# A change to a kernel

A Trainium2 kernel in Tile. Each change is traced through the code before it is run; then its result is given, and at the end why.

## The inputs

The reference program's inputs, by name, type and shape:

~~~text
x: float32 [8, 256, 256]
ctx_768: float32 [8, 120, 192]
L0_attn_in_proj_weight: float32 [768, 256]
L0_attn_in_proj_bias: float32 [768]
L0_attn_out_proj_weight: float32 [256, 256]
L0_attn_out_proj_bias: float32 [256]
L0_xattn_Wq: float32 [256, 256]
L0_xattn_bq: float32 [256]
L0_xattn_Wk: float32 [192, 256]
L0_xattn_bk: float32 [256]
L0_xattn_Wv: float32 [192, 256]
L0_xattn_bv: float32 [256]
L0_ffn_gate_w: float32 [256, 8]
L0_ffn_w1: float32 [8, 256, 1024]
L0_ffn_b1: float32 [8, 1024]
L0_ffn_w2: float32 [8, 1024, 256]
L0_ffn_b2: float32 [8, 256]
L1_attn_qw: float32 [256, 256]
L1_attn_kw: float32 [256, 256]
L1_attn_vw: float32 [256, 256]
L1_attn_ow: float32 [256, 256]
L1_xattn_w_q: float32 [256, 256]
L1_xattn_b_q: float32 [256]
L1_xattn_w_k: float32 [192, 256]
L1_xattn_b_k: float32 [256]
L1_xattn_w_v: float32 [192, 256]
L1_xattn_b_v: float32 [256]
L1_xattn_w_o: float32 [256, 256]
L1_xattn_b_o: float32 [256]
L1_ffn_gate_w: float32 [32, 256]
L1_ffn_w_gate_up: float32 [32, 256, 256]
L1_ffn_w_down: float32 [32, 128, 256]
L1_ffn_shared_w_gate_up: float32 [256, 256]
L1_ffn_shared_w_down: float32 [128, 256]
L2_attn_Wq: float32 [256, 256]
L2_attn_bq: float32 [256]
L2_attn_Wkd: float32 [256, 128]
L2_attn_bkd: float32 [128]
L2_attn_Wku: float32 [64, 512]
L2_attn_bku: float32 [512]
L2_attn_Wo: float32 [256, 256]
L2_attn_bo: float32 [256]
L2_xattn_W_d2v: float32 [256, 192]
L2_xattn_b_d2v: float32 [256]
L2_xattn_W_img: float32 [256, 256]
L2_xattn_b_img: float32 [256]
L2_xattn_W_txt: float32 [256, 256]
L2_xattn_b_txt: float32 [256]
L2_xattn_W_att0: float32 [128, 256]
L2_xattn_b_att0: float32 [128]
L2_xattn_W_att1: float32 [128, 256]
L2_xattn_b_att1: float32 [128]
L2_xattn_W_f1: float32 [1024, 512]
L2_xattn_b_f1: float32 [1024]
L2_xattn_W_f2: float32 [256, 1024]
L2_xattn_b_f2: float32 [256]
L2_ffn_Wq: float32 [512, 256]
L2_ffn_keys: float32 [4, 128, 2, 64]
L2_ffn_down_embed: float32 [4096, 256]
L2_ffn_up_embed: float32 [4096, 256]
L2_ffn_Wg: float32 [1024, 256]
L2_ffn_Wu: float32 [1024, 256]
L2_ffn_Wd: float32 [256, 1024]
L3_attn_in_proj_w: float32 [256, 512]
L3_attn_in_proj_b: float32 [512]
L3_attn_conv_w: float32 [256, 1, 3]
L3_attn_conv_b: float32 [256]
L3_attn_logit_a: float32 [256]
L3_attn_ssm_b: float32 [256]
L3_attn_ssm_c: float32 [256]
L3_attn_ssm_d: float32 [256]
L3_attn_out_proj_w: float32 [256, 256]
L3_attn_out_proj_b: float32 [256]
L3_attn_ln_w: float32 [256]
L3_attn_ln_b: float32 [256]
L3_xattn_Wq: float32 [256, 512]
L3_xattn_Wk: float32 [192, 512]
L3_xattn_Wv: float32 [192, 512]
L3_xattn_Wo: float32 [512, 256]
L3_xattn_bo: float32 [256]
L3_ffn_w1: float32 [256, 1024]
L3_ffn_b1: float32 [1024]
L3_ffn_w2: float32 [1024, 256]
L3_ffn_b2: float32 [256]
~~~

## The kernel

This version passes the check below. Parts that the changes do not touch are left out, as marked.

~~~python
import math
from contextlib import ExitStack
from itertools import chain
import numpy as np
import concourse.bass as bass
import concourse.tile as tile
from concourse import bass_isa, mybir
from concourse.masks import make_identity
F32 = mybir.dt.float32
BF16 = mybir.dt.bfloat16
I32 = mybir.dt.int32
U32 = mybir.dt.uint32
AF = mybir.ActivationFunctionType
ALU = mybir.AluOpType
AX = mybir.AxisListType
PSUM = bass.MemoryType.PSUM
P = 128
B, S, D = 8, 256, 256
NT = B * S // P
NTOK = B * S
# ... lines 21 to 33 left out
class Net:
    def __init__(self, ctx: ExitStack, tc: tile.TileContext, ins, out):
        self.tc, self.nc, self.ins, self.out = tc, tc.nc, ins, out
        nc = self.nc
        self.const = ctx.enter_context(tc.tile_pool(name="const", bufs=1))
# ... lines 39 to 41 left out
        self.ident = self.const.tile([P, P], F32, name="ident")
        make_identity(nc, self.ident)
        self.ones = self.const.tile([1, P], F32, name="ones")
        nc.gpsimd.memset(self.ones, 1.0)
        self.X = self.const.tile([P, NT, D], F32, name="X")
        self.xT = self.const.tile([P, 2, NTOK], F32, name="xT")
        self.xT4 = self.xT.rearrange("p c (t n) -> p c t n", n=P)
        for b in range(B):
            nc.sync.dma_start(
                self.X[:, 2 * b : 2 * b + 2, :],
# ... lines 52 to 55 left out
        self.consts = self.const.tile([P, ins["consts"].shape[1]], F32, name="consts")
        nc.scalar.dma_start(self.consts, ins["consts"])
        self.earlier = self.const.tile([P, P], BF16, name="earlier")
        nc.vector.tensor_copy(self.earlier, self.cst("earlier"))
        self.causal = self.const.tile([P, P], BF16, name="causal")
        nc.vector.tensor_scalar(self.causal, self.cst("later"), -1e30, None, ALU.mult)
        self.later_k = self.const.tile([P, P], BF16, name="later_k")
        nc.vector.tensor_scalar(self.later_k, self.cst("sooner"), -1e30, None, ALU.mult)
        self.other = self.const.tile([P, P], BF16, name="other")
        nc.vector.tensor_scalar(self.other, self.cst("other"), -1e30, None, ALU.mult)
        self.ident_bf = self.const.tile([P, P], BF16, name="ident_bf")
        nc.vector.tensor_copy(self.ident_bf, self.ident)
        self.ones_bf = self.const.tile([P, P], BF16, name="ones_bf")
        nc.gpsimd.memset(self.ones_bf, 1.0)
        self.ctxT = self.const.tile([P, 2, NCTX], F32, name="ctxT")
        nc.scalar.dma_start(self.ctxT, ins["ctxT"].rearrange("p (c n) -> p c n", c=2))
        self.gate1 = self.const.tile([P, 2, 32], F32, name="gate1")
        nc.scalar.dma_start(self.gate1, ins["l1f_gate"].rearrange("p (c n) -> p c n", c=2))
        self.avg = self.const.tile([P, 2, B], F32, name="avg")
        self.w_scale = self.const.tile([P, len(L2X)], F32, name="w_scale")
        self.half = self.const.tile([P, 2], F32, name="half")
        nc.gpsimd.memset(self.half, -0.5)
# ... lines 78 to 83 stand in the diff
    def col(self, name):
        o, n = LAYOUT.cols[name]
        return self.cols[:, o : o + n]
    def cst(self, name):
        o, n = LAYOUT.consts[name]
        return self.consts[:, o : o + n]
    def load(self, *specs, rows=(), flat=None, spare=0):
        self.wset ^= 1
        srcs = [self.ins[name] for name, _ in specs]
        brow = [LAYOUT.rows[name] for name in rows]
        total = sum(src.shape[1] for src in srcs) + sum(n for _, n in brow) + spare
        whole = self.wpool.tile([P, total], F32, name=f"w{self.wset}")
        out, o = [], 0
        for (name, kc), src in zip(specs, srcs):
# ... lines 98 to 101 left out
        for at, n in brow:
            self.nc.sync.dma_start(whole[0:1, o : o + n], self.ins["rows"][:, at : at + n])
            out.append(whole[0:1, o : o + n])
            o += n
        if spare:
            out.append(whole[:, o:])
        return (out, whole) if flat else out
    def mm(self, out, pairs, bias=None, m=P):
        last = len(pairs) - 1
        for n, (lhsT, rhs) in enumerate(pairs):
            self.nc.tensor.matmul(out, lhsT=lhsT, rhs=rhs, start=n == 0, stop=n == last and bias is None)
# ... lines 113 to 142 left out
    def transpose_into_xT(self, i0, step):
        nc = self.nc
        pt = self.ps_t.tile([P, 2, 2, P], F32, name="pt")
        for c in range(2):
            for j in range(2):
                nc.tensor.transpose(pt[:, c, j, :], self.X[:, i0 + j * step, c * P : (c + 1) * P], self.ident)
        nc.scalar.copy(self.xT4[:, :, i0 : i0 + step + 1 : step, :], pt)
    def finish(self, i0, step, z, last=False):
        self.finish_x(i0, step, z, last)
        if not last:
            self.transpose_into_xT(i0, step)
    def finish_x(self, i0, step, z, last=False):
        nc = self.nc
        mv, r = self.norm_stats(z, 2)
        for j in range(2):
            i = i0 + j * step
            nc.vector.tensor_scalar(
                self.X[:, i, :], z[:, j, :], mv[:, j, 0:1], r[:, j : j + 1], ALU.subtract, ALU.mult
            )
            if last:
                nc.sync.dma_start(self.out[i // 2, (i % 2) * P : (i % 2 + 1) * P, :], self.X[:, i, :])
    def start(self):
        nc = self.nc
        xg = self.xT.rearrange("p c (g n) -> p c g n", n=P)
        for b in range(B):
            pt = self.ps_t.tile([P, 2, 2, P], F32, name="pt")
            for c in range(2):
                for j in range(2):
                    nc.tensor.transpose(pt[:, c, j, :], self.X[:, 2 * b + j, c * P : (c + 1) * P], self.ident)
            src = pt.rearrange("p c j (a g) -> p c g (j a)", g=16)
            for c in range(2):
                (nc.vector.tensor_copy if c else nc.scalar.copy)(xg[:, c, :, 16 * b : 16 * b + 16], src[:, c])
    def load_l0_attn(self):
        return self.load(*((f"l0a_w{n}", 2) for n in "qkvo"), rows=("l0a_bv", "l0a_bout"))
    def l0_attn(self, w):
        nc = self.nc
        wq, wk, wv, wo, bv, bo = w
        rows = [slice(32 * r, 32 * r + 32) for r in range(4)]
        of = [slice(0, P), slice(P, 2 * P)]
        xs = self.xT.rearrange("p c (g n) -> p c g n", n=P)
        with ExitStack() as ctx:
            work, low, vps = self.attn16_pools(ctx, "a0", P, 2)
            pool = ctx.enter_context(self.tc.tile_pool(name="a0a", bufs=1))
            aT = pool.tile([P, 2, NTOK], F32, name="aT")
            bv, bo = self.everywhere(bv, work, "bv"), self.everywhere(bo, work, "bo")
            groups = aT.rearrange("p c (n g) -> p c g n", g=16)
            other = self.other.unsqueeze(1).to_broadcast([P, 4, P])
            q, k = {}, {}
            def pair(t):
                src = xs[:, :, 2 * t : 2 * t + 4, :]
                qv, kv = (work.tile([P, 2, 2, 512], F32, name=name) for name in ("qv", "kv"))
                self.project16(qv, wq, src, self.col("l0a_bq"), 512, "q")
                self.project16(kv, wk, src, self.col("l0a_bk"), 512, "k")
                for n in range(4):
                    pv = self.bank([P, 512])[:, :D]
                    self.mm(pv, [(src[:, c, n, :], wv[:, c, :]) for c in range(2)])
                    self.values16(vps[t // 2 % 2][:, n // 2, n % 2, :], pv, P, bv)
                for n in range(2):
                    q[t + n], k[t + n] = (v[:, :, :, n * S : (n + 1) * S] for v in (qv, kv))
            def largest(t, j):
                low5 = low[t % 2][:, j].rearrange("p m (r u w) -> p r m u w", u=2, w=16)
                self.four_banks(
                    [P, 4, P],
                    (lambda sc: sc, other),
                    lambda r: [
                        (2 * m + u, q[t][rows[r], u, m, of[j]], k[t][rows[r], u, m, of[j]])
                        for m in range(2) for u in range(2)
                    ],
                    lambda r, sc: nc.vector.tensor_reduce(low5[:, r, :, :, 0], sc, AX.X, ALU.max, negate=True),
                )
            def exps(t, m):
                e = work.tile([P, 4, 2, 2, P], F32, name="e0")
                self.four_banks(
                    [P, 4, P],
                    (lambda sc: sc, other),
                    lambda r: [
                        (2 * u + j, k[t][rows[r], u, m, of[j]], q[t][rows[r], u, m, of[j]])
# ... lines 220 to 238 left out
            def project_out(b):
# ... lines 240 to 242 left out
                po = self.bank([P, 2, D])
# ... lines 244 to 268 left out
    def project_T(self, dst, w, src, n, ps, bias=None, scale=1.0):
# ... lines 270 to 272 left out
        for m in range(dst.shape[1]):
            for o in range(0, n, 512):
                e = min(o + 512, n)
                pp = ps.tile([P, 512], F32, name="pp")
# ... lines 277 to 287 left out
    def l0_xattn(self, w):
        nc, tc = self.nc, self.tc
        wq, wk, wv, bv = w
        with (
            tc.tile_pool(name="x0", bufs=1) as pool,
            tc.tile_pool(name="x0w", bufs=3) as work,
            tc.tile_pool(name="x0p", bufs=2, space=PSUM) as ps,
# ... lines 295 to 301 left out
                pv = ps.tile([P, 512], F32, name="pp")
# ... lines 303 to 328 left out
                    pa = ps.tile([P, 512], F32, name="pp")
# ... lines 330 to 335 left out
        work = ctx.enter_context(tc.tile_pool(name=name + "w", bufs=2))
# ... lines 337 to 381 left out
    def largest16(self, qv, kv, low, sizes, causal):
        nc = self.nc
        rows = [slice(32 * r, 32 * r + 32) for r in range(4)]
        later = self.causal.unsqueeze(1)
# ... lines 386 to 422 left out
    def exps16(self, qv, kv, sizes, causal, work):
        nc = self.nc
        rows = [slice(32 * r, 32 * r + 32) for r in range(4)]
        later = self.later_k.unsqueeze(1)
# ... lines 427 to 448 left out
    def divided16(self, out, av, work, parts=1):
# ... lines 450 to 460 left out
        both = work.tile([P, 2 * P], F32, name="sides")
# ... lines 462 to 465 left out
    def sums16(self, b, e, vps, sizes, wo, bo, work, then=None):
        nc = self.nc
        last = len(sizes) - 1
# ... lines 469 to 486 left out
        def project_out():
            z = work.tile([P, 2, D], F32, name="z")
            po = self.bank([P, 2, D])
# ... lines 490 to 498 left out
    def attention16(self, project, low, vps, sizes, causal, wo, bo, work, then=None):
# ... lines 500 to 509 left out
        before = []
        for b in range(B):
# ... lines 512 to 514 left out
            here, e = self.exps16(q[b], k[b], sizes, causal, work)
# ... lines 516 to 531 left out
    def project16(self, dst, w, src, bias, n, kind):
# ... lines 533 to 538 left out
        for u in range(2):
            for m in range(2):
                own = self.cst(f"{kind}own{u}")
# ... lines 542 to 545 left out
                        both = self.tmp.tile([P, 1], F32, name="both")
# ... lines 547 to 549 left out
                    both = self.tmp.tile([P, 1], F32, name="both")
# ... lines 551 to 562 left out
    def l1_xattn(self, w):
        nc = self.nc
        wq, wk, wv, wo, bv, bo = w
        with ExitStack() as ctx:
            work, low, vps = self.attn16_pools(ctx, "x1", SC, 1)
            bv, bo = self.everywhere(bv, work, "bv"), self.everywhere(bo, work, "bo")
# ... lines 569 to 582 left out
            def choose(b):
                xd = self.xd1[1 + b * S : 1 + (b + 1) * S, :].rearrange("(t p) d -> p t d", p=P)
# ... lines 585 to 602 left out
                    total = self.w_sums[:, j : j + 1] if not a else work.tile([P, 1], F32, name="more")
# ... lines 604 to 613 left out
    def l2_attn(self, w):
        nc = self.nc
        wq, wkd, wku, wo, bku, bo = w
        with ExitStack() as ctx:
            work, low, vps = self.attn16_pools(ctx, "a2", P, 2)
            bku, bo = self.everywhere(bku, work, "bku"), self.everywhere(bo, work, "bo")
# ... lines 620 to 637 left out
    def l1_attn(self, w):
        nc = self.nc
        wq, wqs, wk, wks, wv, wo = w
        turn = self.consts[:, LAYOUT.consts["cos"][0] : LAYOUT.consts["sin"][0] + S]
        turn = turn.rearrange("p (c s) -> p c s", c=2).unsqueeze(2).to_broadcast([P, 2, 2, S])
        with ExitStack() as ctx:
            work, low, vps = self.attn16_pools(ctx, "a1", P, 2)
            def project(b, vp):
                xs = self.xT[:, :, b * S : (b + 2) * S]
                qv, kv = (work.tile([P, 2, 2, 512], F32, name=name) for name in ("qv", "kv"))
                for m in range(2):
                    for dst, ws, kind in ((kv, (wk, wks), "k"), (qv, (wq, wqs), "q")):
                        t = work.tile([P, 2, 2, S], F32, name="turned")
# ... lines 651 to 656 left out
                        for u in range(2):
                            nc.scalar.activation(
                                dst[:, u, m, :], t[:, 0], AF.Identity,
                                scale=self.cst(f"{kind}own{u}"),
# ... lines 661 to 691 left out
        before = pool.tile([P, NT + 1, E], BF16, name="before")
# ... lines 693 to 710 left out
    def in_dram(self, pool, dram):
        nc = self.nc
        xd = dram.tile([NTOK + 1, D], F32, name="xd")
# ... lines 714 to 721 left out
    def takers(self, place, group, K, pool, work, ps, keep):
# ... lines 723 to 728 left out
        own = pool.tile([P, NT, K, 2, n], BF16, name="own")
# ... lines 730 to 738 left out
                at = work.tile([P, places], BF16, name="at")
# ... lines 740 to 752 left out
    def gather_rows(self, out, table, index, rows=None):
        self.nc.gpsimd.indirect_dma_start(
            out=out,
            out_offset=None,
            in_=table,
            in_offset=bass.IndirectOffsetOnAxis(ap=index, axis=0),
            **({} if rows is None else dict(bounds_check=rows - 1, oob_is_err=False)),
        )
# ... lines 761 to 772 left out
    def l0_ffn(self, w):
        nc, tc = self.nc, self.tc
        (gate,) = w
        E, FC = 8, 8
        NB = NT + E - 1
        with (
            tc.tile_pool(name="f0", bufs=1) as pool,
            tc.tile_pool(name="f0w", bufs=3) as work,
            tc.tile_pool(name="f0d", bufs=1, space=bass.MemoryType.DRAM) as dram,
        ):
            with tc.tile_pool(name="f0r", bufs=1, space=PSUM) as ps:
# ... lines 784 to 804 left out
            xd = self.in_dram(pool, dram)
# ... lines 806 to 820 left out
            with tc.tile_pool(name="f0t", bufs=1, space=PSUM) as ps:
# ... lines 822 to 833 left out
            turns = [n // 2 + n % 2 * first for n in range(NB)]
            same = pool.tile([P, NB], F32, name="same")
# ... lines 836 to 843 left out
            with tc.tile_pool(name="f0p", bufs=2, space=PSUM) as ps:
                for turn, n in enumerate(turns):
# ... lines 846 to 853 left out
                    hT = work.tile([P, FC, P], F32, name="hT")
# ... lines 855 to 863 left out
                    py = ps.tile([P, D], F32, name="py")
# ... lines 865 to 885 left out
    def route1(self, E, K, C, gw, slot, pool, work, ps, keep):
# ... lines 887 to 902 left out
        before = pool.tile([P, NT + 1, E], BF16, name="before")
        nc.vector.memset(before[:, 0, :], 0.0)
        own = pool.tile([P, K, 2, NT, E], BF16, name="own")
# ... lines 906 to 934 left out
                at = work.tile([P, C], BF16, name="at", bufs=4)
# ... lines 936 to 961 left out
        nc.vector.tensor_tensor(gw, best[:, :, :K], best[:, :, 0:1].to_broadcast([P, NT, K]), ALU.subtract)
        nc.scalar.activation(gw, gw, AF.Exp)
        total = pool.tile([P, NT], F32, name="total")
        nc.vector.tensor_reduce(total, gw, AX.X, ALU.add)
        nc.vector.reciprocal(total, total)
        nc.vector.tensor_tensor(gw, gw, total.unsqueeze(2).to_broadcast([P, NT, K]), ALU.mult)
        return take.rearrange("p n b -> p (n b)")
    def l1_ffn(self, w):
        nc, tc = self.nc, self.tc
        E, K, C = 32, 4, 256
        DROP = E * C
        with (
            tc.tile_pool(name="f1", bufs=1) as keep,
            tc.tile_pool(name="f1w", bufs=3) as work,
            tc.tile_pool(name="f1d", bufs=1, space=bass.MemoryType.DRAM) as dram,
            ExitStack() as ctx,
        ):
# ... lines 979 to 983 left out
            slot = keep.tile([P, NT, K], U32, name="slot")
            xd = self.xd1
            nc.gpsimd.partition_all_reduce(self.w_scale, self.w_sums[:, : len(L2X)], P, bass_isa.ReduceOp.add)
            with (
                tc.tile_pool(name="f1q", bufs=1) as pool,
                tc.tile_pool(name="f1r", bufs=1, space=PSUM) as ps,
# ... lines 990 to 992 left out
            yd = dram.tile([DROP + 1, D], F32, name="yd")
# ... lines 994 to 996 left out
            with tc.tile_pool(name="f1p", bufs=2, space=PSUM) as ps:
                shT = pool.tile([P, NTOK], F32, name="shT")
                for o in range(0, NTOK, 256):
# ... lines 1000 to 1006 left out
                for e in range(E):
# ... lines 1008 to 1010 left out
                    wd = we[:, 2 * D :]
                    xeT = [self.gathered_T(xd, take[:, 2 * e + n : 2 * e + n + 1], work) for n in range(2)]
# ... lines 1013 to 1019 left out
                    hT = work.tile([P, 256], F32, name="hT")
                    self.silu_mul(hT, ph[:, 0, :], ph[:, 1, :], [P, 256], work)
                    py = ps.tile([P, 2, D], F32, name="py")
                    for n in range(2):
                        self.mm(py[:, n, :], [(hT[:, n * P : (n + 1) * P], wd)])
# ... lines 1025 to 1027 left out
                with tc.tile_pool(name="x2a", bufs=2, space=PSUM) as ps2:
                    self.prepare_l2_xattn(pool, ps2)
                for i in range(0, NT, 2):
                    z = work.tile([P, 2, D], F32, name="z")
                    for j in range(2):
                        t = i + j
                        po = ps.tile([P, 2, D], F32, name="py")
                        self.mm(po[:, 0, :], [(shT[:, t * P : (t + 1) * P], sd)])
                        acc = work.tile([P, D], F32, name="acc")
                        nc.vector.tensor_tensor(acc, po[:, 0, :], self.X[:, t, :], ALU.add)
                        for k in range(K):
                            y = work.tile([P, D], F32, name="yg", bufs=6)
                            self.gather_rows(y, yd, slot[:, t, k : k + 1])
# ... lines 1041 to 1045 left out
    def product_keys(self, qT, keys, work, ps):
        nc = self.nc
        H, K = 4, 8
        top = work.tile([P, 2, H, K], F32, name="top")
        top_i = work.tile([P, 2, H, K], U32, name="top_i")
        for half in range(2):
            r = slice(64 * half, 64 * half + 64)
            psim = ps.tile([P, 4, P], F32, name="pp")
# ... lines 1054 to 1056 left out
            nc.scalar.copy(sim, psim)
# ... lines 1058 to 1061 left out
            yield
        pairs = work.tile([P, H, K, K], F32, name="pairs", bufs=1)
        nc.vector.tensor_tensor(
            pairs,
            top[:, 0].unsqueeze(3).to_broadcast([P, H, K, K]),
            top[:, 1].unsqueeze(2).to_broadcast([P, H, K, K]),
            ALU.add,
        )
        best = work.tile([P, H, K], F32, name="best")
        best_i = work.tile([P, H, K], U32, name="best_i")
        for h in range(H):
# ... lines 1073 to 1075 left out
        yield
        which = work.tile([P, 2, H * K], I32, name="which")
        flat = best_i.rearrange("p h k -> p (h k)").bitcast(I32)
        nc.vector.tensor_single_scalar(which[:, 0, :], flat, 3, ALU.arith_shift_right)
        nc.vector.tensor_single_scalar(which[:, 1, :], flat, 7, ALU.bitwise_and)
        which_f = work.tile([P, 2 * H, K], F32, name="which_f")
        nc.vector.tensor_copy(which_f.rearrange("p a k -> p (a k)"), which.rearrange("p a k -> p (a k)"))
        top_f = work.tile([P, 2 * H, K], F32, name="top_f")
        nc.vector.tensor_copy(
            top_f.rearrange("p a k -> p (a k)"), top_i.rearrange("p a h k -> p (a h k)")
        )
        hit = work.tile([P, 2 * H, K, K], F32, name="hit", bufs=1)
        nc.vector.tensor_tensor(
            hit,
            self.cst("iota")[:, :K].unsqueeze(1).unsqueeze(1).to_broadcast([P, 2 * H, K, K]),
            which_f.unsqueeze(3).to_broadcast([P, 2 * H, K, K]),
            ALU.is_equal,
        )
# ... lines 1094 to 1104 stand in the diff
        total = work.tile([P, H], F32, name="total")
        nc.vector.tensor_reduce(total, prob, AX.X, ALU.add)
        nc.vector.reciprocal(total, total)
        nc.vector.tensor_tensor(prob, prob, total.unsqueeze(2).to_broadcast([P, H, K]), ALU.mult)
        past = work.tile([P, H, K], F32, name="past")
        nc.vector.scalar_tensor_tensor(
            past.rearrange("p h k -> p (h k)"), row, 4096.0, prob.rearrange("p h k -> p (h k)"), ALU.is_ge, ALU.mult
        )
# ... lines 1113 to 1127 stand in the diff
            attend = self.context_batches((wq, wk, wv, wo, bo), pool3, ps3)
            later = iter(())
            with (
                tc.tile_pool(name="f2", bufs=1) as pool,
# ... lines 1132 to 1138 stand in the diff
            w4 = self.load(("l3f_w1", 2), ("l3f_w2", 8), rows=("l3f_b2",))
            pool = ctx.enter_context(tc.tile_pool(name="f3", bufs=1))
            work = ctx.enter_context(tc.tile_pool(name="f3w", bufs=2))
            ps = ctx.enter_context(tc.tile_pool(name="f3p", bufs=2, space=PSUM))
            for _ in later:
# ... lines 1144 to 1150 stand in the diff
        NR, G = 4, 4
        table = self.ins["l2f_table"]
        rowbufs = [pool.tile([P, G, 2 * D], F32, name=f"rows{n}") for n in range(NR)]
        for n, t in enumerate(rowbufs):
            (nc.vector if n % 2 else nc.gpsimd).memset(t, 0.0)
        final = pool.tile([P, 2 * D], F32, name="final")
# ... lines 1157 to 1162 stand in the diff
                pp = ps.tile([P, 2, CH], F32, name="pp")
                for n in range(2):
                    self.mm(
                        pp[:, n, :],
                        [(wq[:, c, (m + n) * P : (m + n + 1) * P], self.xT[:, c, o : o + CH]) for c in range(2)],
                    )
                (nc.scalar.copy if m else nc.vector.tensor_copy)(qT[:, m : m + 2, :], pp)
            yield
# ... lines 1171 to 1178 stand in the diff
                state["routed"] = []
# ... lines 1180 to 1185 stand in the diff
            for f in range(FC):
                pp = ps.tile([P, 2, CH], F32, name="pp")
                for n, ww in enumerate((wg, wu)):
                    self.mm(
                        pp[:, n, :], [(ww[:, c, f * P : (f + 1) * P], self.xT[:, c, o : o + CH]) for c in range(2)]
                    )
                self.silu_mul(hT[:, f, :], pp[:, 0, :], pp[:, 1, :], [P, CH], work)
                if f % 2:
                    next(later, None)
# ... lines 1195 to 1203 stand in the diff
                nc.vector.scalar_tensor_tensor(rest, final[:, D:], at_end, self.X[:, i, :], ALU.mult, ALU.add)
# ... lines 1205 to 1231 stand in the diff
            self.finish(2 * b, 1, z)
        return batch
    def convolution_batches(self, w, pool, ps):
        nc = self.nc
        win, wout, bout, ln_w, ln_b = w
        bias = self.col("l3a_bin")
        decay = pool.tile([P, 2], F32, name="decay")
        nc.scalar.activation(decay, self.col("l3a_logit_a"), AF.Sigmoid)
        affine = pool.tile([P, 2, D], F32, name="affine")
        for n, row in enumerate((ln_w, ln_b)):
            pp = ps.tile([P, D], F32, name="s")
            nc.tensor.matmul(pp, lhsT=self.ones, rhs=row, start=True, stop=True)
            nc.scalar.copy(affine[:, n, :], pp)
        def batch(b):
            o = b * S
            oT = pool.tile([P, 2, S], F32, name="oT")
            for c in range(2):
                pp = ps.tile([P, 2, S], F32, name="s")
                for n, m in enumerate((2 + c, c)):
                    self.mm(
                        pp[:, n, :], [(win[:, k, m * P : (m + 1) * P], self.xT[:, k, o : o + S]) for k in range(2)]
                    )
                yield
                v = pool.tile([P, S], F32, name="v")
                nc.scalar.activation(v, pp[:, 0, :], AF.Silu, bias=bias[:, 2 + c : 3 + c])
                taps = [self.col(f"l3a_conv{k}")[:, c : c + 1] for k in range(3)]
                lv = pool.tile([P, S], F32, name="lv")
                nc.vector.tensor_scalar(lv, v, taps[1], self.col("l3a_conv_b")[:, c : c + 1], ALU.mult, ALU.add)
                nc.vector.scalar_tensor_tensor(lv[:, 1:], v[:, : S - 1], taps[0], lv[:, 1:], ALU.mult, ALU.add)
                nc.vector.scalar_tensor_tensor(lv[:, : S - 1], v[:, 1:], taps[2], lv[:, : S - 1], ALU.mult, ALU.add)
                yield
                bv = pool.tile([P, S], F32, name="bv")
                nc.scalar.activation(bv, lv, AF.Copy, scale=self.col("l3a_ssm_b")[:, c : c + 1])
                dv = pool.tile([P, S], F32, name="dv")
                nc.scalar.activation(dv, lv, AF.Copy, scale=self.col("l3a_ssm_d")[:, c : c + 1])
                yield
                h = pool.tile([P, S], F32, name="h")
                nc.vector.tensor_tensor_scan(
                    h, decay[:, c : c + 1].to_broadcast([P, S]), bv, 0.0, ALU.mult, ALU.add
# ... lines 1271 to 1273 left out
                yield
                nc.vector.scalar_tensor_tensor(oT[:, c, :], pp[:, 1, :], bias[:, c : c + 1], dv, ALU.add, ALU.mult)
            z = pool.tile([P, 2, D], F32, name="z3")
            po = ps.tile([P, 2, D], F32, name="s")
            for j in range(2):
                self.mm(
                    po[:, j, :], [(oT[:, c, j * P : (j + 1) * P], wout[:, c, :]) for c in range(2)], bias=bout
                )
            yield
            x = self.X[:, 2 * b : 2 * b + 2, :]
            nc.vector.tensor_tensor(z, po, x, ALU.add)
# ... lines 1285 to 1289 left out
            nc.vector.tensor_tensor(z, z, affine[:, 0:1, :].to_broadcast([P, 2, D]), ALU.mult)
            nc.vector.tensor_tensor(z, z, affine[:, 1:2, :].to_broadcast([P, 2, D]), ALU.add)
            nc.vector.tensor_tensor(z, z, x, ALU.add)
            yield
            self.finish(2 * b, 1, z)
            yield
        return batch
    def context_batches(self, w, pool, ps):
        nc = self.nc
        wq, wk, wv, wo, bo = w
# ... lines 1300 to 1302 left out
        half = [slice(0, HD), slice(HD, 2 * HD)]
        out_bias = pool.tile([P, D], F32, name="out_bias")
        pp = ps.tile([P, D], F32, name="s")
        nc.tensor.matmul(pp, lhsT=self.ones, rhs=bo, start=True, stop=True)
        nc.scalar.copy(out_bias, pp)
        def batch(b):
            z = pool.tile([P, 2, D], F32, name="z3")
            nc.vector.tensor_tensor(
                z, self.X[:, 2 * b : 2 * b + 2, :], out_bias.unsqueeze(1).to_broadcast([P, 2, D]), ALU.add
# ... lines 1312 to 1315 left out
            for m in range(4):
                self.mm(pk[:, m, :], [(wk[:, c, m * P : (m + 1) * P], ctxT[:, c, :]) for c in range(2)])
            pv = ps.tile([P, 512], F32, name="s")
            self.mm(pv[:SC], [(ctxT[:, c, :], wv[:, c, :]) for c in range(2)])
            yield
            nc.scalar.copy(kT, pk)
            nc.vector.tensor_copy(v1[:, :, :HD], pv[:SC].rearrange("p (h d) -> p h d", d=HD))
            qT = pool.tile([P, 4, S], F32, name="qT3")
            for m in range(0, 4, 2):
                pq = ps.tile([P, 2, S], F32, name="s")
                for n in range(2):
                    self.mm(
                        pq[:, n, :],
                        [
                            (wq[:, c, (m + n) * P : (m + n + 1) * P], self.xT[:, c, b * S : (b + 1) * S])
# ... lines 1331 to 1333 left out
                yield
                nc.scalar.mul(qT[:, m : m + 2, :], pq, HD**-0.5)
            for j in range(2):
# ... lines 1337 to 1345 left out
                yield
                es = []
                for r in range(2):
                    nm = pool.tile([P, 4], F32, name="nm", bufs=2)
                    nc.vector.tensor_reduce(nm, scs[r], AX.X, ALU.max, negate=True)
# ... lines 1351 to 1353 left out
                yield
                for r in range(2):
                    pt = self.ps_t.tile([P, 4, P], F32, name="pt")
                    for a in range(4):
                        nc.tensor.transpose(pt[:SC, a, :], es[r][:, a, :], self.ident)
                    eT = pool.tile([P, 4, P], F32, name="eT", bufs=2)
                    nc.scalar.copy(eT[:SC], pt[:SC])
                    yield
# ... lines 1362 to 1368 left out
                    nc.vector.tensor_tensor(
                        ctx4[:, r], av[:, :, :HD], inv.unsqueeze(2).to_broadcast([P, 4, HD]), ALU.mult
# ... lines 1371 to 1379 left out
                po = ps.tile([P, D], F32, name="s")
# ... lines 1381 to 1385 left out
    def fixed_point(self, w, pool, work, ps):
        nc = self.nc
        w1, w2, b2_row = w
        FC, T = 8, 256
# ... lines 1390 to 1394 left out
        for o in range(0, NTOK, T):
# ... lines 1396 to 1420 left out
            for j in range(2):
                po = ps.tile([P, D], F32, name="po")
# ... lines 1423 to 1435 left out
        nc.vector.tensor_reduce(m, parts, AX.X, ALU.max, apply_absolute_value=True)
# ... lines 1437 to 1456 left out
    def ternary(self, pool):
# ... lines 1458 to 1463 left out
        scale = self.w_scale
# ... lines 1465 to 1472 left out
        for j, (name, (o, kc, n, _)) in enumerate(where.items()):
# ... lines 1474 to 1483 left out
            out[name] = (q[:, o : o + kc * n].rearrange("p (c n) -> p c n", n=n), scale[:, j : j + 1])
# ... lines 1485 to 1495 left out
    def prepare_l2_xattn(self, pool, ps):
# ... lines 1497 to 1512 left out
        nc.vector.tensor_reduce(self.avg, img.rearrange("p c (b s) -> p c b s", s=SC), AX.X, ALU.add)
        nc.vector.tensor_scalar(self.avg, self.avg, 1.0 / SC, None, ALU.mult)
    def bit_linear_T(self, dst, qw, src, scale, bias, ps):
        nc = self.nc
        n = src.shape[2]
        for m in range(dst.shape[1]):
            for o in range(0, n, 512):
                e = min(o + 512, n)
                pp = ps.tile([P, 512], F32, name="pp")
                self.mm(
                    pp[:, : e - o], [(qw[:, c, m * P : (m + 1) * P], src[:, c, o:e]) for c in range(qw.shape[1])]
                )
                nc.vector.tensor_scalar(
                    dst[:, m, o:e], pp[:, : e - o], scale, bias[:, m : m + 1], ALU.mult, ALU.add
                )
    def l2_xattn(self, w):
        nc, tc = self.nc, self.tc
        FC = 8
        with (
            tc.tile_pool(name="x2", bufs=1) as pool,
            tc.tile_pool(name="x2w", bufs=2) as work,
        ):
            q, kvT, avg, b2_row = self.l2x_q, self.l2x_kvT, self.avg, self.l2x_b2
            fused = pool.tile([P, 2, NTOK], F32, name="fused")
            if True:
                with tc.tile_pool(name="x2a", bufs=3, space=PSUM) as ps:
                    qx, (s,) = self.quantized(q, self.xT, "x", pool, work, "txt")
                    self.bit_linear_T(fused, q["txt"][0], qx, s, self.col("l2x_b_txt"), ps)
                with tc.tile_pool(name="x2b", bufs=2, space=PSUM) as ps:
# ... lines 1542 to 1545 left out
            nc.vector.tensor_reduce(largest[:, 0:1], fused, AX.XY, ALU.max, apply_absolute_value=True)
            nc.vector.tensor_reduce(largest[:, 1:2], avg, AX.XY, ALU.max, apply_absolute_value=True)
            m = self.all_max(largest, pool, "cat")
            inv, (s1,) = self.step_of(m, [q["f1"][1]], pool, "cat")
            qf = pool.tile([P, 2, NTOK], BF16, name="q_act")
            for c in range(2):
                for o in range(0, NTOK, 512):
# ... lines 1553 to 1556 left out
            with (
                tc.tile_pool(name="x2c", bufs=3, space=PSUM) as ps,
                tc.tile_pool(name="x2h", bufs=1) as late,
            ):
                bias = late.tile([P, FC, B], F32, name="bias")
                for f in range(FC):
                    pa = ps.tile([P, 512], F32, name="pp")
# ... lines 1564 to 1567 left out
                def hidden(f, o):
                    pp = ps.tile([P, 512], F32, name="pp")
                    self.mm(pp, [(w1[:, c, f * P : (f + 1) * P], qf[:, c, o : o + 512]) for c in range(2)])
                    return pp
                top = late.tile([P, FC, B], F32, name="top")
                for o in range(0, NTOK, 512):
                    for f in range(FC):
                        b = o // S
                        nc.vector.tensor_reduce(
                            top[:, f, b : b + 2], hidden(f, o).rearrange("p (b s) -> p b s", s=S), AX.X, ALU.max
# ... lines 1578 to 1583 left out
                pp = ps.tile([P, 512], F32, name="pp")
                nc.tensor.matmul(pp[:, :D], lhsT=self.ones, rhs=b2_row, start=True, stop=True)
                nc.scalar.copy(b2, pp[:, :D])
                for o in range(0, NTOK, 512):
                    qh = work.tile([P, FC, 512], BF16, name="qh")
                    for f in range(FC):
                        pp = hidden(f, o)
                        h = work.tile([P, 512], F32, name="h")
                        for b in range(2):
                            n = o // S + b
                            nc.scalar.activation(
                                h[:, b * S : (b + 1) * S],
                                pp[:, b * S : (b + 1) * S],
                                AF.Relu,
                                bias=bias[:, f, n : n + 1],
                                scale=s1,
                            )
                        self.quantize(qh[:, f, :], h, inv, work)
                    for i in range(o // P, o // P + 4, 2):
                        z = work.tile([P, 2, D], F32, name="z")
                        nc.gpsimd.tensor_tensor(
                            z, self.X[:, i : i + 2, :], b2.unsqueeze(1).to_broadcast([P, 2, D]), ALU.add
                        )
                        for j in range(2):
                            t = (i + j) * P - o
                            po = ps.tile([P, D], F32, name="po")
# ... lines 1610 to 1615 stand in the diff
        nc.tensor.transpose(pt, kvb, self.ident)
        kv = work.tile([SC, P], F32, name="kv")
        nc.scalar.copy(kv, pt)
        sc = ps.tile([P, 2, SC], F32, name="sc")
        for j in range(2):
            o = b * S + j * P
            self.mm(sc[:, j, :], [(fused[:, c, o : o + P], kvb) for c in range(2)])
        mx = work.tile([P, 2], F32, name="mx")
        nc.vector.tensor_reduce(mx, sc, AX.X, ALU.max)
        e = work.tile([P, 2, SC], F32, name="e")
        nc.vector.tensor_tensor(e, sc, mx.unsqueeze(2).to_broadcast([P, 2, SC]), ALU.subtract)
        nc.scalar.activation(e, e, AF.Exp, scale=D**-0.5)
        total = work.tile([P, 2], F32, name="total")
        nc.vector.tensor_reduce(total, e, AX.X, ALU.add)
        nc.vector.reciprocal(total, total)
        nc.vector.tensor_tensor(e, e, total.unsqueeze(2).to_broadcast([P, 2, SC]), ALU.mult)
        pt = self.ps_t.tile([SC, 2, P], F32, name="pt")
        for j in range(2):
            nc.tensor.transpose(pt[:, j, :], e[:, j, :], self.ident)
        eT = work.tile([SC, 2 * P], F32, name="eT")
        nc.scalar.copy(eT, pt.rearrange("s j n -> s (j n)"))
        av = ps.tile([P, S], F32, name="av")
        self.mm(av, [(kv, eT)])
        mine = fused[:, :, b * S : (b + 1) * S]
        nc.vector.scalar_tensor_tensor(
            mine, av.unsqueeze(1).to_broadcast([P, 2, S]), 0.1, mine, ALU.mult, ALU.add
        )
class Layout:
    def __init__(self):
        self.rows, self.cols, self.consts = {}, {}, {}
LAYOUT = Layout()
# ... lines 1647 to 1661 left out
def rope():
    inv = 1.0 / np.float32(10000.0) ** (np.arange(0, 16, 2, dtype=np.float32) / np.float32(16))
    angle = np.arange(S, dtype=np.float32)[None] * inv.astype(np.float32)[:, None]
    angle = np.repeat(angle, 2, axis=0).astype(np.float64)
    sign = np.where(np.arange(16) % 2, 1.0, -1.0)[:, None]
    return [np.tile(t, (8, 1)).astype(np.float32) for t in (np.cos(angle), np.sin(angle) * sign)]
def layouts(inp):
# ... lines 1669 to 1671 left out
    win = g["L0_attn_in_proj_weight"].reshape(16, 3, 16, D).transpose(1, 0, 2, 3).reshape(3, D, D)
    bin_ = g["L0_attn_in_proj_bias"].reshape(16, 3, 16).transpose(1, 0, 2).reshape(3, D)
    for n, c in zip("qkv", win):
# ... lines 1675 to 1678 left out
    a["rows"] = pack(
        [
# ... lines 1681 to 1687 left out
            ("l3a_bout", g["L3_attn_out_proj_b"][None]),
            ("l3a_ln_w", g["L3_attn_ln_w"][None]),
            ("l3a_ln_b", g["L3_attn_ln_b"][None]),
            ("l3x_bo", g["L3_xattn_bo"][None]),
# ... lines 1692 to 1694 left out
        LAYOUT.rows,
    )
    a["cols"] = pack(
# ... lines 1698 to 1713 left out
        LAYOUT.cols,
# ... lines 1715 to 1751 left out
    a["consts"] = pack(
# ... lines 1753 to 1778 left out
        net.last = tap is None
# ... lines 1780 to 1792 left out
def kernel(**inputs):
# ... lines 1794 to 1797 left out
    for name, a in layouts(inputs).items():
        a = np.ascontiguousarray(a)
        arrays[f"in_{name}_dram"] = a
        ins[name] = nc.dram_tensor(
# ... lines 1802 to 1808 left out
~~~

## The check

Each version is built for the chip and then run in the instruction-level simulator with its race detector on. The run must end, and the outputs must be finite and agree with the reference within bounds. A version can fail by a data race, a semaphore race, a deadlock, NaN or inf, wrong values, a read of memory that it has not written, or a refusal by the build. The simulator fills memory that was never written with NaN and refuses most reads of bytes that still belong to an earlier tile. Tile gives a tile its slot at its first write; tiles of one tag take their slots in the order in which the code first writes them, while other ready work may be reordered; a deadlock over slots is found when the kernel is built. The race detector takes semaphore waits and drains, with what follows from them, as order. Queue order serves between TensorE's matmuls and transposes, except in the row-tile case below; on another engine it does not order a compute instruction's write after an earlier compute instruction's read, whatever the distance. It also counts as data races, when nothing orders them, two engines on one PSUM bank and 32-partition quadrant, reads included; two matmuls from different row tiles of one tiling mode into one bank and quadrant; and two Pool instructions in which different Q7 cores both read or both write the same 16 partitions, the cores being counted from each operand's start partition. A wait on an engine's compute instruction covers its earlier compute instructions. Most reads of SBUF or PSUM bytes last written under another tensor's name are refused, padding included.

## Change 1, to the kernel above

~~~diff
--- before.py
+++ after.py
@@ -78,6 +78,7 @@
         self.power = False
         dram = ctx.enter_context(tc.tile_pool(name="dram", bufs=1, space=bass.MemoryType.DRAM))
         self.xd1 = dram.tile([NTOK + 1, D], F32, name="xd1")
+        self.xd2 = dram.tile([NTOK, D], F32, name="xd2")
         self.one = self.const.tile([P, 1], F32, name="one")
         nc.gpsimd.memset(self.one, 1.0)
         self.wset = 0
@@ -1094,11 +1095,10 @@
         nc.vector.tensor_tensor(hit, hit, top_f.unsqueeze(2).to_broadcast([P, 2 * H, K, K]), ALU.mult)
         key = work.tile([P, 2, H * K], F32, name="key")
         nc.vector.tensor_reduce(key.rearrange("p a (h k) -> p (a h) k", k=K), hit, AX.X, ALU.add)
-        row = work.tile([P, H * K], F32, name="row")
+        picks = work.tile([P, 2, H * K], F32, name="picks")
+        row = picks[:, 0, :]
         nc.vector.scalar_tensor_tensor(row, key[:, 0, :], float(P), key[:, 1, :], ALU.mult, ALU.add)
-        index = work.tile([P, H * K], U32, name="index", bufs=4)
-        nc.vector.tensor_copy(index, row)
-        prob = work.tile([P, H, K], F32, name="prob", bufs=4)
+        prob = picks[:, 1, :].rearrange("p (h k) -> p h k", k=K)
         nc.vector.tensor_tensor(prob, best, best[:, :, 0:1].to_broadcast([P, H, K]), ALU.subtract)
         nc.scalar.activation(prob, prob, AF.Exp)
         yield
@@ -1113,15 +1113,30 @@
         nc.vector.tensor_tensor(prob, prob, past, ALU.subtract)
         last = work.tile([P, 1], F32, name="last", bufs=4)
         nc.vector.tensor_reduce(last, past, AX.XY, ALU.add)
-        return index, prob, last
+        yield
+        bands = [slice(32 * n, 32 * n + 32) for n in range(4)]
+        pp = ps.tile([P, 512], F32, name="pp")
+        turned = pp[:, : 2 * H * K].rearrange("p (a q g) -> p a q g", a=2, g=4)
+        by_k = picks.rearrange("p a (q k) -> p a q k", k=4)
+        for g in range(4):
+            for k in range(4):
+                nc.tensor.matmul(
+                    turned[bands[k], :, :, g], lhsT=self.ident[:, bands[g]], rhs=by_k[:, :, :, k],
+                    start=True, stop=True, skip_group_check=True,
+                )
+        index = work.tile([P, K, 4], U32, name="index", bufs=4)
+        nc.vector.tensor_copy(index, turned[:, 0])
+        weight = work.tile([P, K, 4], F32, name="weight", bufs=4)
+        nc.scalar.copy(weight, turned[:, 1])
+        return index, weight, last
     def l2_ffn(self, w):
         tc = self.tc
         with ExitStack() as ctx:
             w3 = self.load(
                 ("l3a_win", 2), ("l3a_wout", 2), *((f"l3x_w{n}", 4 if n == "o" else 2) for n in "qkvo"),
-                rows=("l3a_bout", "l3a_ln_w", "l3a_ln_b", "l3x_bo"),
+                rows=("l3a_bout", "l3a_ln_w", "l3a_ln_b", "l3x_bo"), spare=6 * D + 32,
             )
-            win, wout, wq, wk, wv, wo, bout, ln_w, ln_b, bo = w3
+            win, wout, wq, wk, wv, wo, bout, ln_w, ln_b, bo, spare = w3
             pool3 = ctx.enter_context(tc.tile_pool(name="a3", bufs=1))
             ps3 = ctx.enter_context(tc.tile_pool(name="a3p", bufs=2, space=PSUM))
             convolve = self.convolution_batches((win, wout, bout, ln_w, ln_b), pool3, ps3)
@@ -1132,7 +1147,7 @@
                 tc.tile_pool(name="f2w", bufs=2) as work,
                 tc.tile_pool(name="f2p", bufs=2, space=PSUM) as ps,
             ):
-                experts = self.expert_batches(w, pool, work, ps)
+                experts = self.expert_batches(w, spare, pool, work, ps)
                 for b in range(B):
                     experts(b, later)
                     later = chain(convolve(b), attend(b))
@@ -1144,7 +1159,7 @@
                 pass
             self.power = True
             self.fixed_point(w4, pool, work, ps)
-    def expert_batches(self, w, pool, work, ps):
+    def expert_batches(self, w, spare, pool, work, ps):
         nc = self.nc
         wq, keys, wg, wu, wd = w
         H, K, FC, CH = 4, 8, 8, 2 * P
@@ -1157,6 +1172,20 @@
         nc.sync.dma_start(final, table[4095:4096, :].to_broadcast([P, 2 * D]))
         junk = pool.tile([P, D], F32, name="junk")
         state = {"turn": 0}
+        bands = [slice(32 * n, 32 * n + 32) for n in range(4)]
+        own = spare[:, 6 * D :]
+        nc.vector.tensor_reduce(own, self.ident.rearrange("p (g t) -> p t g", t=32), AX.X, ALU.add)
+        turns = LAYOUT.consts["cos"][0]
+        halves = [spare[:, n * 2 * D : (n + 1) * 2 * D] for n in range(3)] + [self.consts[:, turns : turns + 2 * S]]
+        halves = [h.rearrange("p (g d) -> p g d", g=2) for h in halves]
+        def spread(i):
+            for n in range(2):
+                o = i * P + n * 2 * 32
+                for band in bands:
+                    nc.sync.dma_start(
+                        halves[i % 2 * 2 + n][band],
+                        self.xd2[o : o + 2 * 32, :].rearrange("(g t) d -> t g d", t=32),
+                    )
         def route(o, out):
             qT = work.tile([P, 4, CH], F32, name="qT", bufs=1)
             for m in range(0, 4, 2):
@@ -1171,8 +1200,8 @@
             for j in range(2):
                 out.append((yield from self.product_keys(qT[:, :, j * P : (j + 1) * P], keys, work, ps)))
                 yield
-        def dot(out, row, i):
-            nc.vector.scalar_tensor_tensor(junk, row, 1.0, self.X[:, i, :], ALU.mult, ALU.mult, accum_out=out)
+        def dot(out, row, x):
+            nc.vector.scalar_tensor_tensor(junk, row, 1.0, x, ALU.mult, ALU.mult, accum_out=out)
         def batch(b, later):
             o = b * CH
             if b == 0:
@@ -1180,6 +1209,8 @@
                 for _ in route(0, state["routed"]):
                     pass
             here, state["routed"] = state["routed"], []
+            for j in range(2):
+                spread(2 * b + j)
             if b + 1 < B:
                 later = chain(route(o + CH, state["routed"]), later)
             hT = work.tile([P, FC, CH], F32, name="hT", bufs=1)
@@ -1195,9 +1226,9 @@
             z = work.tile([P, 2, D], F32, name="z")
             for j in range(2):
                 i = 2 * b + j
-                index, prob, last = here[j]
+                index, weight, last = here[j]
                 at_end = work.tile([P, 1], F32, name="at_end")
-                dot(at_end, final[:, :D], i)
+                dot(at_end, final[:, :D], self.X[:, i, :])
                 nc.scalar.activation(at_end, at_end, AF.Silu)
                 nc.vector.tensor_tensor(at_end, at_end, last, ALU.mult)
                 rest = work.tile([P, D], F32, name="rest")
@@ -1205,27 +1236,31 @@
                 po = ps.tile([P, D], F32, name="po")
                 for f in range(FC):
                     nc.tensor.matmul(
-                        po, lhsT=hT[:, f, j * P : (j + 1) * P], rhs=wd[:, f, :], start=f == 0, stop=False
+                        po, lhsT=hT[:, f, j * P : (j + 1) * P], rhs=wd[:, f, :], start=f == 0, stop=False,
+                        skip_group_check=True,
                     )
-                for g in range(0, H * K, G):
+                for q in range(H * K // 4):
                     rows = rowbufs[state["turn"] % NR]
                     state["turn"] += 1
                     dots = work.tile([P, G], F32, name="dots", bufs=3)
-                    for k in range(G):
-                        self.gather_rows(rows[:, k, :], table, index[:, g + k : g + k + 1], 4096)
-                    for k in range(G):
-                        dot(dots[:, k : k + 1], rows[:, k, :D], i)
+                    for g in range(G):
+                        self.gather_rows(rows[:, g, :], table, index[:, q, g : g + 1], 4096)
+                    for g in range(G):
+                        dot(dots[:, g : g + 1], rows[:, g, :D], halves[i % 2 * 2 + g // 2][:, g % 2, :])
                     next(later, None)
                     nc.scalar.activation(dots, dots, AF.Silu)
-                    nc.vector.tensor_tensor(dots, dots, prob[:, g // K, g % K : g % K + G], ALU.mult)
-                    nc.vector.scalar_tensor_tensor(rest, rows[:, G - 1, D:], dots[:, G - 1 :], rest, ALU.mult, ALU.add)
+                    nc.vector.tensor_tensor(dots, dots, weight[:, q, :], ALU.mult)
+                    sel = work.tile([P, G, 32], F32, name="sel", bufs=3)
+                    nc.vector.tensor_tensor(
+                        sel, own.unsqueeze(1).to_broadcast([P, G, 32]), dots.unsqueeze(2).to_broadcast([P, G, 32]), ALU.mult
+                    )
                     next(later, None)
-                    for k in range(G - 1):
-                        diag = work.tile([P, P], F32, name="diag", bufs=4)
-                        nc.scalar.activation(diag, self.ident, AF.Copy, scale=dots[:, k : k + 1])
-                        nc.tensor.matmul(po, lhsT=diag, rhs=rows[:, k, D:], start=False, stop=g + k == H * K - 2)
-                        if k % 2:
-                            next(later, None)
+                    for g in range(G):
+                        nc.tensor.matmul(
+                            po[bands[g], :], lhsT=sel[:, g, :], rhs=rows[:, g, D:],
+                            start=False, stop=q == H * K // 4 - 1, skip_group_check=True,
+                        )
+                    next(later, None)
                 nc.vector.tensor_tensor(z[:, j, :], po, rest, ALU.add)
             for _ in later:
                 pass
@@ -1610,6 +1645,8 @@
                             self.mm(po, [(qh[:, f, t : t + P], w2[:, f, :]) for f in range(FC)])
                             nc.vector.scalar_tensor_tensor(z[:, j], po, s2, z[:, j], ALU.mult, ALU.add)
                         self.finish(i, 1, z)
+                        xd = self.xd2[i * P : (i + 2) * P, :].rearrange("(t p) d -> p t d", p=P)
+                        nc.sync.dma_start(xd, self.X[:, i : i + 2, :])
     def bit_attend(self, fused, kvb, b, work, ps):
         nc = self.nc
         pt = self.ps_t.tile([SC, P], F32, name="pt")
~~~

### Trace

1. The hunks, in order.
- Constructor: new DRAM tile `xd2`, [2048, 256].
- `product_keys`: `row` and `prob` become the halves of `picks` [128, 2, 32].
- `product_keys` tail: one more `yield`, a PSUM tile of tag `pp`, 16 matmuls into `turned`, and `index` (U32) and `weight` [128, 8, 4] with `bufs=4`.
- `l2_ffn`: the load gains `spare=6 * D + 32`, 1568 floats, which is passed to `expert_batches`.
- `expert_batches`: `own`, four `halves` (three in `spare`, one over cos/sin in `consts`), and `spread` with 8 DMAs per token tile.
- `dot` takes its operand directly. `batch` calls `spread` twice.
- Expert loop: `diag` goes, `sel` comes, and four 32-partition matmuls accumulate into `po`.
- `l2_xattn`: `X` is stored to `xd2` after `finish`.

2. What does `turned` hold? `lhsT=self.ident[:, bands[g]]` is [128, 32], and `rhs=by_k[:, :, :, k]` is [128, 2, 8]. The output is [32, 2, 8] from partition 32k.
- `turned[32k+t, a, q, g] = picks[32g+t, a, 4q+k]`.
- For g=0, k=0: partitions 0-31, columns 0, 4, ..., 60.
- For g=2, k=1: partitions 32-63, columns 2, 6, ..., 62.
- For g=3, k=3: partitions 96-127, columns 3, 7, ..., 63.
- The 16 matmuls cover 128 partitions by 64 columns, and the two copies read exactly columns 0-31 and 32-63. Columns 64-511 are never read.

3. Does `start=True` on every matmul destroy the columns of an earlier g? The Trainium skill, "PSUM — Partial Sum Buffer", states that the first-matmul flag clears written-bits over the bank and quadrant but leaves the data. Nothing accumulates here, so each write stands. Row numbers reach at most 127·128+127 = 16383. They are multiplied by one and summed with zeros, which is exact in fp32, so the U32 conversion gives the same integer as before.

4. Are the outputs at partitions 0, 32, 64 and 96 legal, and do they collide? The Trainium skill, "TensorE: Matmul & The Clock Gate", gives 0/32/64/96 as tile positions and takes the column tile from the output's start partition. Both operands start at partition 0 with 128 rows, so all these matmuls share one row tile and queue order serves between them. They differ only in column tile and write disjoint quadrants.

5. Two readers of one bank. `nc.vector.tensor_copy(index, turned[:, 0])` and `nc.scalar.copy(weight, turned[:, 1])` both read `pp` on all four quadrants. Unordered, that is a bank conflict. Tile serializes any pair of two engines on the same bank within one tensor, and both reads are views of the single tile `pp`. The ScalarE copy therefore waits for the VectorE copy. Tag `pp` stays at 2 KiB, so the pool needs no new bank.

6. Can the slots lock?
- `pp` has 2 slots. No `yield` lies between the new allocation and its last read. The other printed `pp` tiles are also read before their `yield` or `next(later, None)`.
- `picks` lives across two yields, but `route` runs one `product_keys` at a time against 2 slots.
- `index`, `weight` and `last` have two tiles in `here` and two being routed, four against `bufs=4`.
- `sel` is read by its four matmuls one `next` after its write, against 3 slots.
- `for _ in later` drains whatever the changed yield count leaves.
No cycle forms.

7. Who writes `xd2` before `spread` reads it? In `l2_xattn`, o runs 0, 512, 1024, 1536 and i takes o/128 and o/128+2, so i = 0, 2, ..., 14. Each store covers rows i·128 to (i+2)·128, which together make rows 0-2047. The store follows `self.finish(i, 1, z)`, which writes `X[:, i]` and `X[:, i+1]`. `xd2` is a pool tile, so Tile orders the loads after the stores, and the later rewrite of `X` after the stores' reads. The driver that calls the layers is left out. With `l2_ffn` following `l2_xattn`, `xd2` equals the `X` that the old `dot` read.

8. `spread` by hand.
- i=0, n=0: rows 0-63 go to `halves[0]`.
- i=0, n=1: rows 64-127 go to `halves[1]`.
- i=7, n=0: o=896 into `halves[2]`.
- i=15, n=1: o=1984, rows 1984-2047 into `halves[3]`, inside the tensor.
- Each band receives [32, 2, 256] with `[t, g] = row o+32g+t`, and four bands fill 128 partitions.
- `dot` reads `halves[i % 2 * 2 + g // 2][:, g % 2, :]`, which is token i·128 + 32g + t at partition 32k+t, the token whose pick was gathered there.
- Batch b's DMAs overwrite what batch b-1's dots read. All of those dots come earlier in the code on the same tiles, so the write-after-read waits exist.

9. Is `halves[3]` safe over the constants? `l1_attn` takes `consts` from the cos offset to the sin offset plus S as two blocks of S, which is 512 columns. The new slice is `turns : turns + 2 * S`, the same 512 columns, so `iota` is untouched. The only printed reader of that range is `l1_attn`, a layer earlier. The write goes under the name `consts`, so the reads in `dot` are under the name that wrote them.

10. `spare`. `halves[0..2]` take columns 0-1535 and `own` takes 1536-1567. `own[p, t]` is the sum over g of `ident[p, 32g+t]`, which is one where p mod 32 = t. It is written on all partitions before `sel` reads it, under the name of `whole`. The tile grows by 6272 bytes per partition, and the pool grows only if that passes the tag's largest load. In `f2w`, `diag` frees 2048 bytes and `sel` takes 1536. `picks` and `weight` take 1024 against 768 for `row` and `prob`. The other load sizes are left out, so the total cannot be formed.

11. The accumulation in `po`.
- f=0 has `start=True` on 128 partitions by 256 columns, which sets every bit that later matmuls need. `po` has its own bank, so the `turned` matmuls clear nothing there.
- Each band matmul has `start=False` and adds `sum_p sel[p, g, t] · rows[p, g, D+d]` to partition 32g+t. That is the four picks 4q+k of token 32g+t, each scaled by `silu(dot) · weight`.
- q = 0..7 covers all 32 picks. The fourth row, formerly folded into `rest`, is now the g=3 matmul, and `rest` keeps only `final` and `X`.
- `stop` falls at q=7 on each band.
- Picks of 4096 or more are skipped by the bounds check. Their weight is zero after `prob - past`, which precedes the matmuls, and `rowbufs` start at zero, so stale rows are finite and contribute nothing.

12. Neighbours and operands. The new VectorE reduce and `sel` product read SBUF from partition 0. GpSimd gains no compute instruction, and the gathers still take a [128, 1] U32 column. No DMA touches PSUM. Removing `diag` drops the ScalarE-to-TensorE waits on that tile, and `sel` brings its own VectorE-to-TensorE wait.

13. Weighing. The index mapping closes in steps 2, 8 and 11, every new read has a writer under its own name, and no slot cycle appears. The riskiest new access is the pair of reads of `pp` by VectorE and ScalarE. It is closed by `pp = ps.tile([P, 512], F32, name="pp")` making both reads views of one tile. What remains possible is a build refusal over SBUF space or over the strided outputs at partition 96, and the printed lines show neither. The version should pass.

Verdict before the run: it passes the check (chance of passing: 66 in 100).

### Result

The version passed the check. It also gave the right result on a Trainium2 chip.

## Why change 1 passed

A near version failed with a data race:

~~~text
PsumBankConflict: PSUM bank conflict (core 0): PE WRITE(pp_14332) and the earlier PE WRITE(pp_14332) both use PSUM bank 4, partitions 0-31, and nothing orders them: the earlier instruction is PE instruction #7107 and engine PE is only synchronized with PE instructions through #7106. PSUM collision: two Tensor Engine matmuls from different row tiles (stationary operands at SBUF partitions 0 and 32, tiling mode 32x32) write the same PSUM bank quadrant (partitions 0-31 and 0-31) without ordering. The PE array runs different row tiles of one tiling mode concurrently; on trn2 this is NRT error 1004 (PSUM_COLLISION) at 4 or more fp32 columns per matmul and silently wrong sums at 1-2 columns.
[cut]
~~~

From that version to this one:

~~~diff
--- before.py
+++ after.py
@@ -1119,8 +1119,8 @@
         turned = pp[:, : 2 * H * K].rearrange("p (a q g) -> p a q g", a=2, g=4)
         by_k = picks.rearrange("p a (q k) -> p a q k", k=4)
-        for k in range(4):
-            for g in range(4):
+        for g in range(4):
+            for k in range(4):
                 nc.tensor.matmul(
-                    turned[bands[k], :, :, g], lhsT=self.ident[bands[g], bands[g]], rhs=by_k[bands[g], :, :, k],
+                    turned[bands[k], :, :, g], lhsT=self.ident[:, bands[g]], rhs=by_k[:, :, :, k],
                     start=True, stop=True, skip_group_check=True,
                 )
~~~

The most fragile place is the 16 matmuls that fill `turned`: for one k, four of them (g = 0..3) write the same PSUM bank and quadrant of `pp`, in different columns. The rule comes from the Trainium skill, "PSUM — Partial Sum Buffer": column tiles may share a bank on disjoint partitions, but different row tiles may not access one bank at the same time, and software must keep them apart. The check adds that queue order does not serve across row tiles.

The line that holds is `lhsT=self.ident[:, bands[g]], rhs=by_k[:, :, :, k]`. Both operands start at partition 0 with 128 rows, so every matmul uses one row tile. The zeros of `ident` do the selecting.

The near version used `lhsT=self.ident[bands[g], bands[g]]` and `rhs=by_k[bands[g], :, :, k]`, which places each g on its own row tile. The message names two writes of `pp_14332`, stationary operands at partitions 0 and 32, output partitions 0-31: likely k=0 with g=0 and g=1. Each writes 2·8 = 16 fp32 columns, above the 4 at which message and skill page both give error 1004. The swapped loop order alone would leave those row tiles on one quadrant, four matmuls apart (not run).

The new `po[bands[g], :]` matmuls are safe likewise: `sel[:, g, :]` and `rows[:, g, D:]` span 128 partitions from 0. The chip run gave the right result.

The trace in hindsight. Step 4 decided it: "Both operands start at partition 0 with 128 rows, so all these matmuls share one row tile". Its closing sentence, that the matmuls "differ only in column tile and write disjoint quadrants", is false: only different k give different column tiles and quadrants, while the four g of one k share a column tile and a quadrant and write different columns of it. The conclusion stands, because one row tile with queue order is enough for them. Step 13 ranked the two reads of `pp` as riskiest; the near version broke at the row tiles instead. Step 11 traced the sums in `po` without stating the row-tile check for the band matmuls. Steps 7 and 9 rested on left-out lines (layer order, other readers of cos/sin), step 6 on `pp` uses partly left out, and step 10 left the space total unformed. The build accepted the space and the strided outputs at partition 96, and the outputs agreeing with the reference settle the `xd2` and `consts` doubts.

To carry over. When several small matmuls are added that write one PSUM bank, read the start partition and row count of each `lhsT` and `rhs`: slices of one tiling mode starting at 0, 32, 64, 96 are different row tiles and must not share a bank and quadrant unordered, while full 128-row operands keep them on one row tile.
